# A change to a kernel

A Trainium2 kernel in Tile for eight cores. Each change is traced through the code before it is run; then its result is given, and at the end why.

## The inputs

From the reference program:

~~~python
kernel_name = 'mk_seq_preln_d2_jaxref_r4_504046'
~~~

The reference program's inputs, by name, type and shape, before any split over the cores:

~~~text
L0_attn_y_all: bfloat16 [4, 2048, 256]
L0_attn_Wq: bfloat16 [64, 256]
L0_attn_bq: bfloat16 [64]
L0_attn_Wk: bfloat16 [64, 256]
L0_attn_bk: bfloat16 [64]
L0_attn_Wv: bfloat16 [64, 256]
L0_attn_bv: bfloat16 [64]
L0_attn_Wo: bfloat16 [256, 64]
L0_attn_bo: bfloat16 [256]
L0_ffn_weight: bfloat16 [256, 256]
L0_ffn_bias: bfloat16 [256]
L1_attn_W_Q: bfloat16 [256, 256]
L1_attn_W_K: bfloat16 [256, 256]
L1_attn_W_V: bfloat16 [256, 256]
L1_attn_W_O: bfloat16 [256, 256]
L1_ffn_W_r: bfloat16 [256, 256]
L1_ffn_W_k: bfloat16 [256, 256]
L1_ffn_W_v: bfloat16 [256, 256]
L1_ffn_mu_r: bfloat16 [256]
L1_ffn_mu_k: bfloat16 [256]
~~~

## The kernel

This version passes the check below. Parts that the changes do not touch are left out, as marked.

~~~python
import heapq
from contextlib import ExitStack
import ml_dtypes
import numpy as np
from concourse import bass, mybir
from concourse.libnrt import ArmIdentity, get_dma_mask_from_physical
BF = mybir.dt.bfloat16
F32 = mybir.dt.float32
ALU = mybir.AluOpType
AF = mybir.ActivationFunctionType
AX = mybir.AxisListType
TS = [256] * 8
NCH = len(TS)
BASE = [sum(TS[:i]) for i in range(NCH)]
KBS = [(c, o) for c in range(NCH) for o in range(TS[c] // 128)]
FAST = 4
BIG = 76.0
LSTAG = [0, 7000, 7000, 8000, 9000, 9000, 10000, 10000]
def run(streams):
    done, started, heap, seq = {}, {}, [], 0
    pend = dict(streams)
    while pend or heap:
        for nm in list(pend):
            fn, deps, dt = pend[nm]
            if all((d[2:] in started) if d.startswith("s:") else (d in done) for d in deps):
                t0 = max([0] + [started[d[2:]] if d.startswith("s:") else done[d] for d in deps]) + dt
                started[nm] = t0
                heapq.heappush(heap, (t0, seq, nm, fn()))
                seq += 1
                del pend[nm]
        t, _, nm, g = heapq.heappop(heap)
        try:
            dt = next(g)
            heapq.heappush(heap, (t + dt, seq, nm, g))
            seq += 1
        except StopIteration:
            done[nm] = t
def input_shard_spec():
    return {
        "L0_attn_y_all": (("core_a", "core_b"), None, None),
        "L1_attn_W_Q": ("hbm", None),
        "L1_attn_W_K": ("hbm", None),
        "L1_attn_W_V": ("hbm", None),
    }
def _tables():
# ... lines 46 to 49 left out
    for L in sorted(set(TS)):
# ... lines 51 to 62 left out
    t["negtri"] = np.tile(np.where(p[None, :] <= p[:, None], 0.0, -1e30), (1, 4)).astype(bf)
# ... lines 64 to 66 left out
    t["cos"] = np.tile(np.cos(ang).astype(np.float32).T, (8, 1)).astype(bf)
    t["sin"] = np.tile(np.sin(ang).astype(np.float32).T, (8, 1)).astype(bf)
# ... lines 69 to 87 left out
def kernel(tc, ins, outs):
    nc = tc.nc
    dve, act, pool, pe, sp = nc.vector, nc.scalar, nc.gpsimd, nc.tensor, nc.sync
    EP = mybir.EngineType.Pool
    ES = mybir.EngineType.SP
# ... lines 93 to 102 left out
    with ExitStack() as es:
        cp = es.enter_context(tc.sbuf_pool(name="const", bufs=1))
        wp = es.enter_context(tc.sbuf_pool(name="work", bufs=2))
        w1 = es.enter_context(tc.sbuf_pool(name="work1", bufs=2))
        wf_ = es.enter_context(tc.sbuf_pool(name="workf", bufs=8))
        wb_ = es.enter_context(tc.sbuf_pool(name="workb", bufs=16))
        pw = es.enter_context(tc.sbuf_pool(name="pexp", bufs=4))
        dp = es.enter_context(tc.tile_pool(name="dram", bufs=1, space=bass.MemoryType.DRAM))
        psS = es.enter_context(tc.psum_pool(name="psS", bufs=2))
        psA = es.enter_context(tc.psum_pool(name="psA", bufs=1))
        psM = es.enter_context(tc.psum_pool(name="psM", bufs=3))
        def ct(shape, dt, name):
            return cp.tile(shape, dt, name=name)
        def mm():
            return psM.tile([128, 512], F32, name="mm")
        def mmb():
            return psM.tile([128, 1024], BF, name="mmb", tag="mm")
        def tf(n, name):
            return wf_.tile([128, 512], F32, name=name, tag="f")[:, 0:n]
        def tb(n, name):
            return wb_.tile([128, 512], BF, name=name, tag="b")[:, 0:n]
        h_sp = sp.partition_id() % 2
        y = a0["y_all"]
        xin = [ct([128, TS[c] // 128, 256], BF, f"xin{c}") for c in range(NCH)]
        def load_x(c):
            o = TS[c] // 2
            nb = o // 128
            sp.dma_start(out=xin[c][:, 0:nb, :],
                         in_=y[0, bass.ds(h_sp * o + BASE[c], o), :].rearrange("(i p) d -> p i d", p=128))
            sp.dma_start(out=xin[c][:, nb:2 * nb, :],
                         in_=y[0, bass.ds(h_sp * (-o) + (BASE[c] + o), o), :].rearrange("(i p) d -> p i d", p=128))
        def ldw(name, shape, src, e, dt=BF):
            t_ = ct(shape, dt, "raw_" + name)
            e.dma_start(out=t_[:], in_=src)
            return t_
        def wfull(w):
            return w[:, :].rearrange("(i p) d -> p i d", p=128)
# ... lines 140 to 158 left out
        MQ = ct([128, 256], BF, "MQ")
        MK = {}
        for L in sorted(set(TS)):
            MK[L] = ct([128, L // 128, L // 2], BF, f"MK{L}")
        def load_mk(L):
            sp.dma_start(out=MK[L][:], in_=tabs[f"mk{L}"][bass.ds(h_sp, 1), :, :, :].rearrange("o p j q -> p (o j) q"))
# ... lines 165 to 176 left out
        KZ = [ct([128, 8, TS[c]], BF, f"KZ{c}") for c in range(NCH)]
# ... lines 178 to 199 left out
        VA = [ct([128, TS[c] // 128, 8, 17], BF, f"VA{c}") for c in range(NCH)]
        QG0 = [ct([68, TS[c]], BF, f"QG0_{c}") for c in range(NCH)]
        QG1 = [ct([128, TS[c]], BF, f"QG1_{c}") for c in range(NCH)]
        XT = [ct([128, 2, 2, TS[c] // 2], BF, f"XT{c}") for c in range(NCH)]
        XH = [ct([128, 256], F32, f"XH{c}") for c in range(NCH)]
        X2 = [ct([128, TS[c] // 256, 256], F32, f"X2_{c}") for c in range(NCH)]
        CT = [ct([128, TS[c] + 1], BF, f"CT{c}") for c in range(NCH)]
        RC = [ct([128, 2, max(TS[c] // 2 + 1, 129)], BF, f"RC{c}") for c in range(NCH)]
        SBG = [c >= NCH - 2 for c in range(NCH)]
        GB = [ct([128, 8, TS[c]], BF, f"GB{c}") if SBG[c] else dp.tile([8, 128, TS[c]], BF, name=f"GB{c}") for c in range(NCH)]
# ... lines 210 to 226 left out
        def init_chunk(e, c):
            e.memset(KT0[c][64:65, :], 1.0)
            e.memset(V0[c][:, :, 64:65], 1.0)
            e.memset(VA[c][:, :, :, 16:17], 1.0)
            e.memset(QG1[c][0:64, :], 0.0)
# ... lines 232 to 238 left out
        def tr(outap, inap):
            n = inap.shape[0]
            pe.transpose(outap, inap, ident[0:n, 0:n])
        K20 = float(2 ** 20 + 1)
        MAG = float(1.5 * 2 ** 14)
# ... lines 244 to 246 left out
        def prep_l0():
            act.copy(bk0[:], bk0b[:])
            act.copy(bq0[:], bq0b[:])
            act.activation(bq8[:], bq0b[:], AF.Copy, scale=0.125)
            ps = mmb()
            for k in range(2):
                tr(ps[:, k * 128:(k + 1) * 128], wkq[:, k * 128:(k + 1) * 128])
            for k in range(2):
# ... lines 255 to 259 left out
            act.copy(Wo0[0:64, 0:256], ps[0:64, 512:768])
        def prep_l0b():
            act.copy(bvp[:, 64:65], bv0b[:])
            ps = mm()
            pe.matmul(ps[0:65, 0:256], bvp[:], Wo0[0:64, 0:256], start=True, stop=True)
            dve.tensor_tensor(Wo0[64:65, 0:256], ps[64:65, 0:256], bo0b[64:65, :], ALU.add)
            src = f0w[:].rearrange("p i d -> p (i d)")
            q0 = tf(512, "q0")
            q1 = tf(512, "q1")
            q2 = tf(512, "q2")
            fo = tb(512, "fo")
            act.activation(q0, src, AF.Copy, scale=K20)
            dve.tensor_tensor(q1, q0, src, ALU.subtract)
            dve.tensor_tensor(q2, q0, q1, ALU.subtract)
            dve.tensor_scalar(fo, q2, MAG, MAG, ALU.add, ALU.subtract)
            ps = mmb()
            for k in range(2):
                for i in range(2):
                    tr(ps[:, k * 256 + i * 128:k * 256 + (i + 1) * 128], fo[:, i * 256 + k * 128:i * 256 + (k + 1) * 128])
            dve.tensor_scalar(Wf0[:].rearrange("p k d -> p (k d)"), ps[:, 0:512], 448.0, -448.0, ALU.min, ALU.max)
        W1 = {}
        def prep_qkv():
            for nm, raw, sc in (("k", w1k, 1.0), ("q", w1q, 0.25), ("v", w1v, 1.0)):
                ps = mmb()
                for k in range(2):
                    tr(ps[:, k * 128:(k + 1) * 128], raw[:, k * 128:(k + 1) * 128])
                W = ct([128, 2, 128], BF, "W1" + nm)
                act.activation(W[:].rearrange("p k d -> p (k d)"), ps[:, 0:256], AF.Copy, scale=sc)
                W1[nm] = W
                if nm != "v":
                    R = ct([128, 2, 128], BF, "W1r" + nm)
                    s4 = ps[:, 0:256].rearrange("p (kh t d) -> p kh t d", t=2, d=8)
                    d4 = R[:].rearrange("p k (h t d) -> p (k h) t d", t=2, d=8)
                    act.activation(d4[:, :, 0, :], s4[:, :, 1, :], AF.Copy, scale=-sc)
                    act.activation(d4[:, :, 1, :], s4[:, :, 0, :], AF.Copy, scale=sc)
                    W1[nm + "r"] = R
        def tr_full(raw):
            ps = mmb()
            for k in range(2):
                for i in range(2):
                    tr(ps[:, k * 256 + i * 128:k * 256 + (i + 1) * 128], raw[:, i, k * 128:(k + 1) * 128])
            return ps
        WF = {}
        mu = ct([128, 2, 2], F32, "mu")
        omu = ct([128, 2, 2], F32, "omu")
        def prep_f():
# ... lines 306 to 308 left out
            WOT = ct([128, 2, 256], BF, "WOT")
            dve.tensor_copy(WOT[:].rearrange("p k d -> p (k d)"), ps[:, 0:512])
            WF["o"] = WOT
            for nm, raw, mi in (("r", wr, 0), ("k", wk, 1)):
                ps = tr_full(raw)
                A = ct([128, 2, 256], BF, "WA" + nm)
                B = ct([128, 2, 256], BF, "WB" + nm)
# ... lines 316 to 323 left out
        def LN(src, n, tag, engs, odt=BF):
            st = wp.tile([128, n, 6], F32, name=f"st_{tag}{n}")
            mv = wp.tile([128, n, 2], F32, name=f"mv_{tag}{n}")
            rs = wp.tile([128, n], F32, name=f"rs_{tag}{n}")
            o = wf_.tile([128, 512], F32, name="ln_" + tag, tag="f") if odt == F32 else w1.tile([128, n * 256], BF, name=f"ln_{tag}{n}")
            o = o[:, 0:n * 256].rearrange("p (i d) -> p i d", d=256)
            for i in range(n):
                dve.bn_stats(st[:, i, :], src[:, i, :])
                dve.bn_aggr(mv[:, i, :], st[:, i, :])
            pool.tensor_scalar(rs[:], mv[:, :, 1], 1e-5, None, ALU.add)
            pool.tensor_tensor(rs[:], rs[:], nhalf[:, 0:n], ALU.pow)
            if "g" in engs or "a" in engs:
                nb = wp.tile([128, n], F32, name=f"nb_{tag}{n}")
                dve.scalar_tensor_tensor(nb[:], mv[:, :, 0], -1.0, rs[:], ALU.mult, ALU.mult)
            for i in range(n):
                if engs[i] == "v":
                    dve.tensor_scalar(o[:, i, :], src[:, i, :], mv[:, i, 0:1], rs[:, i:i + 1], ALU.subtract, ALU.mult)
                elif engs[i] == "g":
                    pool.tensor_scalar(o[:, i, :], src[:, i, :], rs[:, i:i + 1], nb[:, i:i + 1], ALU.mult, ALU.add)
                else:
                    act.activation(o[:, i, :], src[:, i, :], AF.Identity, bias=nb[:, i:i + 1], scale=rs[:, i:i + 1])
            return o
        def transp(src, n, ps):
            for i in range(n):
                for k in range(2):
                    tr(ps[:, (k * n + i) * 128:(k * n + i + 1) * 128], src[:, i, k * 128:(k + 1) * 128])
        def emit_main(coll):
            semi = [0]
            def newsem():
                semi[0] += 1
                return coll.sems[semi[0] - 1]
            def rank_of(arm):
                return arm.logical % 8
            def target(arm, r):
                return inv[arm.logical - arm.logical % 8 + r]
            def send(arm, dst_rank, dst_ap, src_ap, sem):
                pa = target(arm, dst_rank)
                mask = get_dma_mask_from_physical(arm.pa.phys, pa.phys)
                coll.remote_dma(dst_ap, src_ap, remote_sem=sem, pid=pa.pnc, routing_id=pa.rid, dma_engine_mask=mask)
                return bin(mask).count("1")
            xhs = [newsem() for _ in range(NCH)]
            def L0(c):
                T = TS[c]
                O = T // 2
# ... lines 368 to 370 left out
                x = xin[c]
                xn = LN(x, nb, "a", "va" if fast else "vv")
                yield 2500 if nb == 2 else 4000
                ps = mmb()
                transp(xn, nb, ps)
                xT = w1.tile([128, 2, T], BF, name=f"xT0_{T}")
                dve.tensor_copy(xT[:].rearrange("p k t -> p (k t)"), ps[:, 0:2 * T])
                yield 1000
                pk = mm()
                for k in range(2):
                    pe.matmul(pk[0:64, 0:T], Wkq[:, k, 0:64], xT[:, k, :], start=k == 0, stop=k == 1)
                if fast:
                    act.activation(KT0[c][0:64, :], pk[0:64, 0:T], AF.Identity, bias=bk0[:])
                else:
                    dve.tensor_scalar(KT0[c][0:64, :], pk[0:64, 0:T], bk0[:], None, ALU.add)
                pq = mm()
                for k in range(2):
                    pe.matmul(pq[0:64, 0:O], Wkq[:, k, 64:128], xT[:, k, 0:O], start=k == 0, stop=k == 1)
                if fast:
                    act.activation(QT0[c][0:64, :], pq[0:64, 0:O], AF.Identity, bias=bq8[:], scale=0.125)
                else:
                    dve.tensor_scalar(QT0[c][0:64, :], pq[0:64, 0:O], bq0[:], 0.125, ALU.add, ALU.mult)
                pv = mm()
                for i in range(nb):
                    for k in range(2):
                        pe.matmul(pv[:, i * 64:(i + 1) * 64], xT[:, k, i * 128:(i + 1) * 128], Wv0[:, k, :],
# ... lines 397 to 402 left out
                yield 1500 if nb == 2 else 2200
                sq = w1.tile([64, 768], BF, name="sq0")
                pool.tensor_tensor(sq[:, 0:T], KT0[c][0:64, :], KT0[c][0:64, :], ALU.mult)
                pn = mm()
                pe.matmul(pn[0:65, 0:T], sel0[0:64, :], sq[:, 0:T], start=True, stop=True)
                kl = wp.tile([65, 1], F32, name="kl0")
                if c == 0:
                    dve.reduce_max(km0[c][64:65, :], pn[64:65, 0:T], AX.X)
                    exact0(c, 0)
                else:
                    dve.reduce_max(kl[64:65, :], pn[64:65, 0:T], AX.X)
                    dve.tensor_tensor(km0[c][64:65, :], kl[64:65, :], km0[c - 1][64:65, :], ALU.max)
                    kb_ = wp.tile([65, 1], F32, name="kb0")
                    dve.tensor_scalar(kb_[64:65, :], km0[c][64:65, :], -1.0 / 16, BIG, ALU.mult, ALU.add)
                    pool.tensor_tensor(sq[:, 512:512 + O], QT0[c][0:64, :], QT0[c][0:64, :], ALU.mult)
                    pn2 = mm()
                    pe.matmul(pn2[0:65, 0:O], sel0[0:64, :], sq[:, 512:512 + O], start=True, stop=True)
                    dve.tensor_scalar(QT0[c][64:65, :], pn2[64:65, 0:O], -4.0, kb_[64:65, :], ALU.mult, ALU.add)
                yield 2000
                kbs = [kb for kb in KBS if kb[0] <= c]
                per = 512 // O
                av = mm()
                for g0 in range(0, len(kbs), per):
                    grp = kbs[g0:g0 + per]
                    S = mm()
                    for s, (cc, j) in enumerate(grp):
                        st = s == 0
                        if cc == c:
                            pe.matmul(S[:, s * O:(s + 1) * O], ident[:], MK[T][:, j, :], start=st, stop=False, skip_group_check=True)
                            st = False
                        pe.matmul(S[:, s * O:(s + 1) * O], KT0[cc][:, j * 128:(j + 1) * 128], QT0[c][:], start=st, stop=True,
                                  skip_group_check=True)
                    P = tb(512, "P0")
                    act.activation(P[:, 0:len(grp) * O], S[:, 0:len(grp) * O], AF.Exp)
                    for s, (cc, j) in enumerate(grp):
                        pe.matmul(av[0:65, 0:O], V0[cc][:, j, :], P[:, s * O:(s + 1) * O],
                                  start=(g0 + s == 0), stop=(g0 + s == len(kbs) - 1))
                    yield 900 if g0 + per < len(kbs) else 1700
                cx = wp.tile([65, 256], BF, name="cx0")
# ... lines 442 to 444 left out
                    dve.tensor_copy(cx[:, 0:O], av[0:65, 0:O])
                x1 = w1.tile([128, no, 256], F32, name=f"x1_{no}")
                for i in range(no):
                    po = mm()
                    pe.matmul(po[:, 0:257], cx[:, i * 128:(i + 1) * 128], Wo0[:], start=True, stop=True)
                    rc_ = wp.tile([128, 1], F32, name="rc0")
                    dve.reciprocal(rc_[:], po[:, 256:257])
# ... lines 452 to 454 left out
                xf = LN(x1, no, "b", ("a" if fast else "v") * no, F32).rearrange("p i d -> p (i d)")
                W = no * 256
                yield 2500
                qd, qe, xq = tf(W, "qd"), tf(W, "qe"), tb(W, "xq")
                dve.scalar_tensor_tensor(qd, xf, K20, xf, ALU.mult, ALU.subtract)
                dve.scalar_tensor_tensor(qe, xf, K20, qd, ALU.mult, ALU.subtract)
                dve.tensor_scalar(xq, qe, MAG, MAG, ALU.add, ALU.subtract)
                yield 1300 if no == 1 else 2000
                ps = mmb()
                transp(xq.rearrange("p (i d) -> p i d", d=256), no, ps)
                xqT = tb(2 * O, "xqT")
                dve.tensor_scalar(xqT, ps[:, 0:2 * O], 448.0, -448.0, ALU.min, ALU.max)
                yield 900
                pf = mm()
                for i in range(no):
                    for k in range(2):
                        pe.matmul(pf[:, i * 256:(i + 1) * 256], xqT[:, k * O + i * 128:k * O + (i + 1) * 128], Wf0[:, k, :],
# ... lines 472 to 474 left out
                yield 1000
                xn2 = LN(X2[c], no, "c", ("a" if fast else "v") * no)
                yield 2300
                ps = mmb()
                transp(xn2, no, ps)
                xs = tb(2 * O, "xs")
                if fast:
                    act.copy(xs, ps[:, 0:2 * O])
                else:
# ... lines 484 to 498 left out
                        coll.wait_inc(xhs[c], 16, acquire=[XH[c][0:1, :]], expected_ns=1500)
                yield 2200
            def exact0(c, t):
                pe_ = mm()
                pe.matmul(pe_[:, 0:256], ident[:], MQ[:], start=True, stop=False)
                pe.matmul(pe_[:, 0:256], QT0[c][0:64, 0:128], KT0[c][0:64, :], start=False, stop=True)
                m0_ = wp.tile([128, 1], F32, name="m0_")
                dve.tensor_reduce(mn0[:, 64:65], pe_[:, 0:256], AX.X, ALU.max, negate=True)
                pm_ = mm()
                pe.matmul(pm_[0:65, 0:128], mn0[:], ident[:], start=True, stop=True)
                dve.tensor_copy(QT0[c][64:65, 0:128], pm_[64:65, 0:128])
            def P1(c):
                T = TS[c]
                xt = XT[c]
                psl = slice(BASE[c], BASE[c] + T)
                nb = T // 128
                fast = c < FAST
                def proj(w):
                    ps = mm()
                    for k in range(2):
                        pe.matmul(ps[:, 0:T], W1[w][:, k, :], xt[:, :, k, :], start=k == 0, stop=k == 1)
                    return ps[:, 0:T]
                def rope(a, b):
                    t1, t2 = tb(T, "t1"), tb(T, "t2")
                    dve.tensor_tensor(t1, proj(a), cosT[:, psl], ALU.mult)
                    dve.tensor_tensor(t2, proj(b), sinT[:, psl], ALU.mult)
                    return t1, t2
                t1, t2 = rope("k", "kr")
                kr = tb(T, "krot")
                dve.tensor_tensor(kr, t1, t2, ALU.add)
                yield 1500
                for j in range(4):
# ... lines 531 to 540 left out
                dve.tensor_tensor(QG0[c][0:64, :], t1[0:64, :], t2[0:64, :], ALU.add)
                dve.tensor_tensor(QG1[c][64:128, :], t1[64:128, :], t2[64:128, :], ALU.add)
                yield 1500
                pv = mm()
                for i in range(nb):
                    sl, bi = (i * 128) // (T // 2), (i * 128) % (T // 2)
                    for k in range(2):
# ... lines 548 to 552 left out
                else:
                    dve.tensor_copy(VA[c][:, :, :, 0:16], vsrc)
                yield 700
                ksq, qsq = tb(T, "ksq"), tb(T, "qsq")
                pool.tensor_tensor(ksq, kr, kr, ALU.mult)
                pk = mm()
                pe.matmul(pk[0:68, 0:T], sel1[:], ksq, start=True, stop=True)
                yield 600
                if c == 0:
# ... lines 562 to 567 left out
                kl = wp.tile([68, 1], F32, name="kl1")
                dve.reduce_max(kl[:], pk[0:68, 0:T], AX.X)
                dve.tensor_tensor(km1[c][:], kl[:], km1[c - 1][:], ALU.max)
                kb_ = wp.tile([68, 1], F32, name="kb1")
                dve.tensor_scalar(kb_[:], km1[c][:], -1.0 / 8, BIG, ALU.mult, ALU.add)
                pool.tensor_tensor(qsq[0:64, :], QG0[c][0:64, :], QG0[c][0:64, :], ALU.mult)
                pool.tensor_tensor(qsq[64:128, :], QG1[c][64:128, :], QG1[c][64:128, :], ALU.mult)
                pq = mm()
                pe.matmul(pq[0:68, 0:T], sel1[:], qsq, start=True, stop=True)
                if fast:
                    act.activation(QG0[c][64:68, :], pq[64:68, 0:T], AF.Identity, bias=kb_[64:68, :], scale=-2.0)
# ... lines 579 to 582 left out
            def exact1(c, t):
                last = BASE[c] // 128 + t
                mx = None
                for kb in range(last + 1):
                    kc, ki = KBS[kb]
                    ko = ki * 128
                    S = psS.tile([128, 1024], F32, name="S")
                    for g in range(2):
# ... lines 591 to 593 left out
                        Q = QG0[c] if g == 0 else QG1[c]
# ... lines 595 to 598 left out
                    mb = wp.tile([128, 8], F32, name="mx")
# ... lines 600 to 602 left out
                    else:
                        m2 = wp.tile([128, 8], F32, name="mx2")
                        dve.tensor_tensor(m2[:], mx[:], mb[:], ALU.max)
                        mx = m2
                dve.tensor_scalar(mxn[:, 64:68], mx[:, 0:4], -1.0, None, ALU.mult)
                dve.tensor_scalar(mxn[:, 0:4], mx[:, 4:8], -1.0, None, ALU.mult)
                pm = mm()
                pe.matmul(pm[0:68, 0:128], mxn[:], ident[:], start=True, stop=True)
                dve.tensor_copy(QG0[c][64:68, t * 128:(t + 1) * 128], pm[64:68, 0:128])
                dve.tensor_copy(QG1[c][0:4, t * 128:(t + 1) * 128], pm[0:4, 0:128])
            def A1(c):
                T = TS[c]
                nqb = T // 128
                b0 = BASE[c] // 128
                cb = w1.tile([128, nqb, 128], BF, name=f"cb{nqb}")
# ... lines 618 to 620 left out
                def unit(av, kb, h0, ob, first):
# ... lines 622 to 627 left out
                    Q = QG0[c] if g == 0 else QG1[c]
                    S = psS.tile([128, 1024], F32, name="S")
# ... lines 630 to 636 left out
                    P = pw.tile([128, 1024], BF, name="P", tag="P")
                    P3 = P[:].rearrange("p (i q) -> p i q", i=hp)
                    act.activation(P3[:, :, 0:w], S[:].rearrange("p (i q) -> p i q", i=hp)[:, :, 0:w], AF.Exp)
                    for i in range(hp):
                        for qb in range(off // 128, nqb):
                            o = ob(h0 + i, qb)
                            pe.matmul(av[:, o:o + 17], P3[:, i, qb * 128 - off:(qb + 1) * 128 - off], VA[kc][:, ki, h0 + i, :],
                                      start=(first and i == 0 and qb == 0),
                                      stop=(kb == nkb - 1), skip_group_check=True)
                def finish(av, s):
                    a4 = av[:].rearrange("p (b d) -> p b d", d=17)
                    dve.tensor_copy(SUM1[:, c, s, :], a4[:, :, 16])
                    rc_ = wp.tile([128, 16], F32, name="rc1")
                    dve.reciprocal(rc_[:], SUM1[:, c, s, :])
                    H = 4 if T == 512 else 8
                    dst = cb[:].rearrange("p q (g h d) -> p g q h d", h=H, d=16)[:, s if T == 512 else 0]
                    dve.tensor_tensor(dst, a4[:, :, 0:16].rearrange("p (q h) d -> p q h d", h=H),
                                      rc_[:].rearrange("p (q h o) -> p q h o", h=H, o=1).broadcast_to([128, 16 // H, H, 16]), ALU.mult)
                if T == 512:
                    for g in range(2):
                        av = psA.tile([128, 272], F32, name="av")
# ... lines 658 to 662 left out
                else:
                    av = psA.tile([128, 272], F32, name="av")
# ... lines 665 to 667 left out
                            yield 930
                    finish(av, 0)
                    dve.tensor_copy(SUM1[:, c, 1, :], SUM1[:, c, 0, :])
                ps = mmb()
                for qb in range(nqb):
                    tr(ps[:, qb * 128:(qb + 1) * 128], cb[:, qb, :])
                if c > 0:
# ... lines 675 to 677 left out
                O = T // 2
# ... lines 679 to 686 left out
            def F(c):
                T = TS[c]
                O = T // 2
                no = O // 128
                n3 = no + 1
                W = no * 256
                x3 = w1.tile([128, n3, 256], F32, name=f"x3_{n3}")
                po = mm()
                for i in range(no):
                    for s in range(2):
                        pe.matmul(po[:, i * 256:(i + 1) * 256], RC[c][:, s, 1 + i * 128:1 + (i + 1) * 128], WF["o"][:, s, :],
                                  start=(i == 0 and s == 0), stop=s == 1, skip_group_check=True)
                ph = mm()
                for s in range(2):
                    pe.matmul(ph[:, 0:256], RC[c][:, s, 0:128], WF["o"][:, s, :], start=s == 0, stop=s == 1)
                dve.tensor_tensor(x3[:, 0:no, :].rearrange("p i d -> p (i d)"), po[:, 0:W], X2[c][:].rearrange("p i d -> p (i d)"), ALU.add)
                dve.tensor_tensor(x3[:, no, :], ph[:, 0:256], XH[c][:], ALU.add)
                yield 1200
                xn = LN(x3, n3, "d", "v" * n3)
                yield 3300
                ps = mmb()
                transp(xn, n3, ps)
                xt = wp.tile([128, 2, O + 1], BF, name=f"xt3_{O}")
                p4 = ps[:, 0:2 * n3 * 128].rearrange("p (k t) -> p k t", k=2)
                dve.tensor_copy(xt[:, :, 1:O + 1], p4[:, :, 0:O])
                dve.tensor_copy(xt[:, :, 0:1], p4[:, :, O:O + 1])
                yield 1200
                pk = mm()
                for fb in range(2):
                    n = 0
                    for A, o in (("kA", 1), ("kB", 0)):
                        for k in range(2):
                            pe.matmul(pk[:, fb * O:(fb + 1) * O], WF[A][:, k, fb * 128:(fb + 1) * 128], xt[:, k, o:o + O],
                                      start=(fb == 0 and n == 0), stop=n == 3, skip_group_check=True)
                            n += 1
                rk, k2 = tb(2 * O, "rk"), tb(2 * O, "k2")
                dve.tensor_scalar(rk, pk[:, 0:2 * O], 0.0, None, ALU.max)
                dve.tensor_tensor(k2, rk, rk, ALU.mult)
                yield 1600
                pr = mm()
                for i in range(no):
                    n = 0
                    for A, o in (("rA", 1), ("rB", 0)):
                        for k in range(2):
                            pe.matmul(pr[:, i * 256:(i + 1) * 256], xt[:, k, o + i * 128:o + (i + 1) * 128], WF[A][:, k, :],
                                      start=(i == 0 and n == 0), stop=n == 3, skip_group_check=True)
                            n += 1
                th, u, ot = tf(W, "th"), tf(W, "u"), tb(W, "ot")
                act.activation(th, pr[:, 0:W], AF.Tanh, scale=0.5)
                yield 1000
                pv = mm()
                for i in range(no):
                    for fb in range(2):
                        pe.matmul(pv[:, i * 256:(i + 1) * 256], k2[:, fb * O + i * 128:fb * O + (i + 1) * 128], WF["v"][:, fb, :],
                                  start=(i == 0 and fb == 0), stop=fb == 1, skip_group_check=True)
                dve.scalar_tensor_tensor(u, th, 1.0, pv[:, 0:W], ALU.add, ALU.mult)
                dve.tensor_tensor(ot, u, x3[:, 0:no, :].rearrange("p i d -> p (i d)"), ALU.add)
                yield 1500
                sem = newsem()
                for arm in tc.SwitchCoreId([EP, ES], n=128):
# ... lines 747 to 762 left out
            def once(fn):
                fn()
                yield 100
            def init_rest():
                for c in range(1, NCH):
                    init_chunk(dve, c)
            run(dict(
# ... lines 770 to 772 left out
                + [(f"L{c}", (lambda c=c: L0(c), [f"s:L{c - 1}"] if c else ["W0"], LSTAG[c])) for c in range(NCH)]
                + [(f"P{c}", (lambda c=c: P1(c), [f"L{c}", "W1"], 0)) for c in range(NCH)]
                + [(f"A{c}", (lambda c=c: A1(c), [f"P{c}"] + ([f"A{c - 1}"] if c else []), 300)) for c in range(NCH)]
                + [(f"F{c}", (lambda c=c: F(c), [f"A{c}", "WF"], 2500)) for c in range(NCH)]))
        shared = [t_[:] for t_ in XT + XH + RC + GB]
        with tc.collective(replica_groups=[list(range(8))], sems=4 * NCH, shared_outs=shared) as coll:
            emit_main(coll)
~~~

## The check

Each version is built for the chip and then run in the instruction-level simulator with its race detector on. The run must end, and the outputs must be finite and agree with the reference within bounds. A version can fail by a data race, a semaphore race, a deadlock, NaN or inf, wrong values, a read of memory that it has not written, or a refusal by the build. The simulator fills memory that was never written with NaN and refuses most reads of bytes that still belong to an earlier tile. Tile gives a tile its slot at its first write; tiles of one tag take their slots in the order in which the code first writes them, while other ready work may be reordered; a deadlock over slots is found when the kernel is built.

## Change 1, to the kernel above

~~~diff
--- before.py
+++ after.py
@@ -15,7 +15,8 @@
 KBS = [(c, o) for c in range(NCH) for o in range(TS[c] // 128)]
 FAST = 4
 BIG = 76.0
-LSTAG = [0, 7000, 7000, 8000, 9000, 9000, 10000, 10000]
+LSTAG = [0, 8000, 8000, 8000, 8000, 8000, 8000, 8000]
+FDEF = [4, 5, 5, 6, 6, 6, 7, 7]
 def run(streams):
     done, started, heap, seq = {}, {}, [], 0
     pend = dict(streams)
@@ -104,23 +105,34 @@
         cp = es.enter_context(tc.sbuf_pool(name="const", bufs=1))
         wp = es.enter_context(tc.sbuf_pool(name="work", bufs=2))
         w1 = es.enter_context(tc.sbuf_pool(name="work1", bufs=2))
-        wf_ = es.enter_context(tc.sbuf_pool(name="workf", bufs=8))
-        wb_ = es.enter_context(tc.sbuf_pool(name="workb", bufs=16))
         pw = es.enter_context(tc.sbuf_pool(name="pexp", bufs=4))
         dp = es.enter_context(tc.tile_pool(name="dram", bufs=1, space=bass.MemoryType.DRAM))
         psS = es.enter_context(tc.psum_pool(name="psS", bufs=2))
         psA = es.enter_context(tc.psum_pool(name="psA", bufs=1))
-        psM = es.enter_context(tc.psum_pool(name="psM", bufs=3))
+        psL = es.enter_context(tc.psum_pool(name="psL", bufs=2))
+        psP = es.enter_context(tc.psum_pool(name="psP", bufs=1))
         def ct(shape, dt, name):
             return cp.tile(shape, dt, name=name)
-        def mm():
-            return psM.tile([128, 512], F32, name="mm")
-        def mmb():
-            return psM.tile([128, 1024], BF, name="mmb", tag="mm")
-        def tf(n, name):
-            return wf_.tile([128, 512], F32, name=name, tag="f")[:, 0:n]
-        def tb(n, name):
-            return wb_.tile([128, 512], BF, name=name, tag="b")[:, 0:n]
+        def psum(stream):
+            pl = psL if stream == "L" else psP
+            def mm():
+                return pl.tile([128, 512], F32, name="mm" + stream, tag="mm")
+            def mmb():
+                return pl.tile([128, 1024], BF, name="mmb" + stream, tag="mm")
+            return mm, mmb
+        def scratch(stream, nf, nb_):
+            pf = es.enter_context(tc.sbuf_pool(name="f" + stream, bufs=nf))
+            pb = es.enter_context(tc.sbuf_pool(name="b" + stream, bufs=nb_))
+            def tf(n, name):
+                return pf.tile([128, 512], F32, name=name + stream, tag="f")[:, 0:n]
+            def tb(n, name):
+                return pb.tile([128, 512], BF, name=name + stream, tag="b")[:, 0:n]
+            return tf, tb
+        mmL, mmbL = psum("L")
+        mmP, mmbP = psum("P")
+        tfL, tbL = scratch("L", 4, 6)
+        tfP, tbP = scratch("P", 1, 10)
+        tfF, tbF = scratch("F", 2, 4)
         h_sp = sp.partition_id() % 2
         y = a0["y_all"]
         xin = [ct([128, TS[c] // 128, 256], BF, f"xin{c}") for c in range(NCH)]
@@ -248,7 +260,7 @@
             act.copy(bk0[:], bk0b[:])
             act.copy(bq0[:], bq0b[:])
             act.activation(bq8[:], bq0b[:], AF.Copy, scale=0.125)
-            ps = mmb()
+            ps = mmbL()
             for k in range(2):
                 tr(ps[:, k * 128:(k + 1) * 128], wkq[:, k * 128:(k + 1) * 128])
             for k in range(2):
@@ -260,19 +272,19 @@
             act.copy(Wo0[0:64, 0:256], ps[0:64, 512:768])
         def prep_l0b():
             act.copy(bvp[:, 64:65], bv0b[:])
-            ps = mm()
+            ps = mmL()
             pe.matmul(ps[0:65, 0:256], bvp[:], Wo0[0:64, 0:256], start=True, stop=True)
             dve.tensor_tensor(Wo0[64:65, 0:256], ps[64:65, 0:256], bo0b[64:65, :], ALU.add)
             src = f0w[:].rearrange("p i d -> p (i d)")
-            q0 = tf(512, "q0")
-            q1 = tf(512, "q1")
-            q2 = tf(512, "q2")
-            fo = tb(512, "fo")
+            q0 = tfL(512, "q0")
+            q1 = tfL(512, "q1")
+            q2 = tfL(512, "q2")
+            fo = tbL(512, "fo")
             act.activation(q0, src, AF.Copy, scale=K20)
             dve.tensor_tensor(q1, q0, src, ALU.subtract)
             dve.tensor_tensor(q2, q0, q1, ALU.subtract)
             dve.tensor_scalar(fo, q2, MAG, MAG, ALU.add, ALU.subtract)
-            ps = mmb()
+            ps = mmbL()
             for k in range(2):
                 for i in range(2):
                     tr(ps[:, k * 256 + i * 128:k * 256 + (i + 1) * 128], fo[:, i * 256 + k * 128:i * 256 + (k + 1) * 128])
@@ -280,7 +292,7 @@
         W1 = {}
         def prep_qkv():
             for nm, raw, sc in (("k", w1k, 1.0), ("q", w1q, 0.25), ("v", w1v, 1.0)):
-                ps = mmb()
+                ps = mmbP()
                 for k in range(2):
                     tr(ps[:, k * 128:(k + 1) * 128], raw[:, k * 128:(k + 1) * 128])
                 W = ct([128, 2, 128], BF, "W1" + nm)
@@ -294,7 +306,7 @@
                     act.activation(d4[:, :, 1, :], s4[:, :, 0, :], AF.Copy, scale=sc)
                     W1[nm + "r"] = R
         def tr_full(raw):
-            ps = mmb()
+            ps = mmbP()
             for k in range(2):
                 for i in range(2):
                     tr(ps[:, k * 256 + i * 128:k * 256 + (i + 1) * 128], raw[:, i, k * 128:(k + 1) * 128])
@@ -325,7 +337,7 @@
             st = wp.tile([128, n, 6], F32, name=f"st_{tag}{n}")
             mv = wp.tile([128, n, 2], F32, name=f"mv_{tag}{n}")
             rs = wp.tile([128, n], F32, name=f"rs_{tag}{n}")
-            o = wf_.tile([128, 512], F32, name="ln_" + tag, tag="f") if odt == F32 else w1.tile([128, n * 256], BF, name=f"ln_{tag}{n}")
+            o = tfL(512, "ln_" + tag) if odt == F32 else w1.tile([128, n * 256], BF, name=f"ln_{tag}{n}")
             o = o[:, 0:n * 256].rearrange("p (i d) -> p i d", d=256)
             for i in range(n):
                 dve.bn_stats(st[:, i, :], src[:, i, :])
@@ -361,6 +373,7 @@
                 mask = get_dma_mask_from_physical(arm.pa.phys, pa.phys)
                 coll.remote_dma(dst_ap, src_ap, remote_sem=sem, pid=pa.pnc, routing_id=pa.rid, dma_engine_mask=mask)
                 return bin(mask).count("1")
+            lastF = []
             xhs = [newsem() for _ in range(NCH)]
             def L0(c):
                 T = TS[c]
@@ -371,26 +384,26 @@
                 x = xin[c]
                 xn = LN(x, nb, "a", "va" if fast else "vv")
                 yield 2500 if nb == 2 else 4000
-                ps = mmb()
+                ps = mmbL()
                 transp(xn, nb, ps)
                 xT = w1.tile([128, 2, T], BF, name=f"xT0_{T}")
                 dve.tensor_copy(xT[:].rearrange("p k t -> p (k t)"), ps[:, 0:2 * T])
                 yield 1000
-                pk = mm()
+                pk = mmL()
                 for k in range(2):
                     pe.matmul(pk[0:64, 0:T], Wkq[:, k, 0:64], xT[:, k, :], start=k == 0, stop=k == 1)
                 if fast:
                     act.activation(KT0[c][0:64, :], pk[0:64, 0:T], AF.Identity, bias=bk0[:])
                 else:
                     dve.tensor_scalar(KT0[c][0:64, :], pk[0:64, 0:T], bk0[:], None, ALU.add)
-                pq = mm()
+                pq = mmL()
                 for k in range(2):
                     pe.matmul(pq[0:64, 0:O], Wkq[:, k, 64:128], xT[:, k, 0:O], start=k == 0, stop=k == 1)
                 if fast:
                     act.activation(QT0[c][0:64, :], pq[0:64, 0:O], AF.Identity, bias=bq8[:], scale=0.125)
                 else:
                     dve.tensor_scalar(QT0[c][0:64, :], pq[0:64, 0:O], bq0[:], 0.125, ALU.add, ALU.mult)
-                pv = mm()
+                pv = mmL()
                 for i in range(nb):
                     for k in range(2):
                         pe.matmul(pv[:, i * 64:(i + 1) * 64], xT[:, k, i * 128:(i + 1) * 128], Wv0[:, k, :],
@@ -403,7 +416,7 @@
                 yield 1500 if nb == 2 else 2200
                 sq = w1.tile([64, 768], BF, name="sq0")
                 pool.tensor_tensor(sq[:, 0:T], KT0[c][0:64, :], KT0[c][0:64, :], ALU.mult)
-                pn = mm()
+                pn = mmL()
                 pe.matmul(pn[0:65, 0:T], sel0[0:64, :], sq[:, 0:T], start=True, stop=True)
                 kl = wp.tile([65, 1], F32, name="kl0")
                 if c == 0:
@@ -415,16 +428,16 @@
                     kb_ = wp.tile([65, 1], F32, name="kb0")
                     dve.tensor_scalar(kb_[64:65, :], km0[c][64:65, :], -1.0 / 16, BIG, ALU.mult, ALU.add)
                     pool.tensor_tensor(sq[:, 512:512 + O], QT0[c][0:64, :], QT0[c][0:64, :], ALU.mult)
-                    pn2 = mm()
+                    pn2 = mmL()
                     pe.matmul(pn2[0:65, 0:O], sel0[0:64, :], sq[:, 512:512 + O], start=True, stop=True)
                     dve.tensor_scalar(QT0[c][64:65, :], pn2[64:65, 0:O], -4.0, kb_[64:65, :], ALU.mult, ALU.add)
                 yield 2000
                 kbs = [kb for kb in KBS if kb[0] <= c]
                 per = 512 // O
-                av = mm()
+                av = mmL()
                 for g0 in range(0, len(kbs), per):
                     grp = kbs[g0:g0 + per]
-                    S = mm()
+                    S = mmL()
                     for s, (cc, j) in enumerate(grp):
                         st = s == 0
                         if cc == c:
@@ -432,7 +445,7 @@
                             st = False
                         pe.matmul(S[:, s * O:(s + 1) * O], KT0[cc][:, j * 128:(j + 1) * 128], QT0[c][:], start=st, stop=True,
                                   skip_group_check=True)
-                    P = tb(512, "P0")
+                    P = tbL(512, "P0")
                     act.activation(P[:, 0:len(grp) * O], S[:, 0:len(grp) * O], AF.Exp)
                     for s, (cc, j) in enumerate(grp):
                         pe.matmul(av[0:65, 0:O], V0[cc][:, j, :], P[:, s * O:(s + 1) * O],
@@ -445,7 +458,7 @@
                     dve.tensor_copy(cx[:, 0:O], av[0:65, 0:O])
                 x1 = w1.tile([128, no, 256], F32, name=f"x1_{no}")
                 for i in range(no):
-                    po = mm()
+                    po = mmL()
                     pe.matmul(po[:, 0:257], cx[:, i * 128:(i + 1) * 128], Wo0[:], start=True, stop=True)
                     rc_ = wp.tile([128, 1], F32, name="rc0")
                     dve.reciprocal(rc_[:], po[:, 256:257])
@@ -455,17 +468,17 @@
                 xf = LN(x1, no, "b", ("a" if fast else "v") * no, F32).rearrange("p i d -> p (i d)")
                 W = no * 256
                 yield 2500
-                qd, qe, xq = tf(W, "qd"), tf(W, "qe"), tb(W, "xq")
+                qd, xq = tfL(W, "qd"), tbL(W, "xq")
                 dve.scalar_tensor_tensor(qd, xf, K20, xf, ALU.mult, ALU.subtract)
-                dve.scalar_tensor_tensor(qe, xf, K20, qd, ALU.mult, ALU.subtract)
-                dve.tensor_scalar(xq, qe, MAG, MAG, ALU.add, ALU.subtract)
+                dve.scalar_tensor_tensor(qd, xf, K20, qd, ALU.mult, ALU.subtract)
+                dve.tensor_scalar(xq, qd, MAG, MAG, ALU.add, ALU.subtract)
                 yield 1300 if no == 1 else 2000
-                ps = mmb()
+                ps = mmbL()
                 transp(xq.rearrange("p (i d) -> p i d", d=256), no, ps)
-                xqT = tb(2 * O, "xqT")
+                xqT = tbL(2 * O, "xqT")
                 dve.tensor_scalar(xqT, ps[:, 0:2 * O], 448.0, -448.0, ALU.min, ALU.max)
                 yield 900
-                pf = mm()
+                pf = mmL()
                 for i in range(no):
                     for k in range(2):
                         pe.matmul(pf[:, i * 256:(i + 1) * 256], xqT[:, k * O + i * 128:k * O + (i + 1) * 128], Wf0[:, k, :],
@@ -475,9 +488,9 @@
                 yield 1000
                 xn2 = LN(X2[c], no, "c", ("a" if fast else "v") * no)
                 yield 2300
-                ps = mmb()
+                ps = mmbL()
                 transp(xn2, no, ps)
-                xs = tb(2 * O, "xs")
+                xs = tbL(2 * O, "xs")
                 if fast:
                     act.copy(xs, ps[:, 0:2 * O])
                 else:
@@ -499,12 +512,12 @@
                         coll.wait_inc(xhs[c], 16, acquire=[XH[c][0:1, :]], expected_ns=1500)
                 yield 2200
             def exact0(c, t):
-                pe_ = mm()
+                pe_ = mmL()
                 pe.matmul(pe_[:, 0:256], ident[:], MQ[:], start=True, stop=False)
                 pe.matmul(pe_[:, 0:256], QT0[c][0:64, 0:128], KT0[c][0:64, :], start=False, stop=True)
                 m0_ = wp.tile([128, 1], F32, name="m0_")
                 dve.tensor_reduce(mn0[:, 64:65], pe_[:, 0:256], AX.X, ALU.max, negate=True)
-                pm_ = mm()
+                pm_ = mmL()
                 pe.matmul(pm_[0:65, 0:128], mn0[:], ident[:], start=True, stop=True)
                 dve.tensor_copy(QT0[c][64:65, 0:128], pm_[64:65, 0:128])
             def P1(c):
@@ -514,17 +527,17 @@
                 nb = T // 128
                 fast = c < FAST
                 def proj(w):
-                    ps = mm()
+                    ps = mmP()
                     for k in range(2):
                         pe.matmul(ps[:, 0:T], W1[w][:, k, :], xt[:, :, k, :], start=k == 0, stop=k == 1)
                     return ps[:, 0:T]
                 def rope(a, b):
-                    t1, t2 = tb(T, "t1"), tb(T, "t2")
+                    t1, t2 = tbP(T, "t1"), tbP(T, "t2")
                     dve.tensor_tensor(t1, proj(a), cosT[:, psl], ALU.mult)
                     dve.tensor_tensor(t2, proj(b), sinT[:, psl], ALU.mult)
                     return t1, t2
                 t1, t2 = rope("k", "kr")
-                kr = tb(T, "krot")
+                kr = tbP(T, "krot")
                 dve.tensor_tensor(kr, t1, t2, ALU.add)
                 yield 1500
                 for j in range(4):
@@ -541,7 +554,7 @@
                 dve.tensor_tensor(QG0[c][0:64, :], t1[0:64, :], t2[0:64, :], ALU.add)
                 dve.tensor_tensor(QG1[c][64:128, :], t1[64:128, :], t2[64:128, :], ALU.add)
                 yield 1500
-                pv = mm()
+                pv = mmP()
                 for i in range(nb):
                     sl, bi = (i * 128) // (T // 2), (i * 128) % (T // 2)
                     for k in range(2):
@@ -553,9 +566,9 @@
                 else:
                     dve.tensor_copy(VA[c][:, :, :, 0:16], vsrc)
                 yield 700
-                ksq, qsq = tb(T, "ksq"), tb(T, "qsq")
+                ksq, qsq = tbP(T, "ksq"), tbP(T, "qsq")
                 pool.tensor_tensor(ksq, kr, kr, ALU.mult)
-                pk = mm()
+                pk = mmP()
                 pe.matmul(pk[0:68, 0:T], sel1[:], ksq, start=True, stop=True)
                 yield 600
                 if c == 0:
@@ -572,7 +585,7 @@
                 dve.tensor_scalar(kb_[:], km1[c][:], -1.0 / 8, BIG, ALU.mult, ALU.add)
                 pool.tensor_tensor(qsq[0:64, :], QG0[c][0:64, :], QG0[c][0:64, :], ALU.mult)
                 pool.tensor_tensor(qsq[64:128, :], QG1[c][64:128, :], QG1[c][64:128, :], ALU.mult)
-                pq = mm()
+                pq = mmP()
                 pe.matmul(pq[0:68, 0:T], sel1[:], qsq, start=True, stop=True)
                 if fast:
                     act.activation(QG0[c][64:68, :], pq[64:68, 0:T], AF.Identity, bias=kb_[64:68, :], scale=-2.0)
@@ -606,7 +619,7 @@
                         mx = m2
                 dve.tensor_scalar(mxn[:, 64:68], mx[:, 0:4], -1.0, None, ALU.mult)
                 dve.tensor_scalar(mxn[:, 0:4], mx[:, 4:8], -1.0, None, ALU.mult)
-                pm = mm()
+                pm = mmP()
                 pe.matmul(pm[0:68, 0:128], mxn[:], ident[:], start=True, stop=True)
                 dve.tensor_copy(QG0[c][64:68, t * 128:(t + 1) * 128], pm[64:68, 0:128])
                 dve.tensor_copy(QG1[c][0:4, t * 128:(t + 1) * 128], pm[0:4, 0:128])
@@ -637,13 +650,20 @@
                     P = pw.tile([128, 1024], BF, name="P", tag="P")
                     P3 = P[:].rearrange("p (i q) -> p i q", i=hp)
                     act.activation(P3[:, :, 0:w], S[:].rearrange("p (i q) -> p i q", i=hp)[:, :, 0:w], AF.Exp)
-                    for i in range(hp):
-                        for qb in range(off // 128, nqb):
-                            o = ob(h0 + i, qb)
-                            pe.matmul(av[:, o:o + 17], P3[:, i, qb * 128 - off:(qb + 1) * 128 - off], VA[kc][:, ki, h0 + i, :],
-                                      start=(first and i == 0 and qb == 0),
-                                      stop=(kb == nkb - 1), skip_group_check=True)
+                    def avs():
+                        for i in range(hp):
+                            for qb in range(off // 128, nqb):
+                                o = ob(h0 + i, qb)
+                                pe.matmul(av[:, o:o + 17], P3[:, i, qb * 128 - off:(qb + 1) * 128 - off], VA[kc][:, ki, h0 + i, :],
+                                          start=(first and i == 0 and qb == 0),
+                                          stop=(kb == nkb - 1), skip_group_check=True)
+                    avq.append(avs)
+                    if len(avq) > 2:
+                        avq.pop(0)()
+                avq = []
                 def finish(av, s):
+                    while avq:
+                        avq.pop(0)()
                     a4 = av[:].rearrange("p (b d) -> p b d", d=17)
                     dve.tensor_copy(SUM1[:, c, s, :], a4[:, :, 16])
                     rc_ = wp.tile([128, 16], F32, name="rc1")
@@ -668,7 +688,7 @@
                             yield 930
                     finish(av, 0)
                     dve.tensor_copy(SUM1[:, c, 1, :], SUM1[:, c, 0, :])
-                ps = mmb()
+                ps = mmbP()
                 for qb in range(nqb):
                     tr(ps[:, qb * 128:(qb + 1) * 128], cb[:, qb, :])
                 if c > 0:
@@ -691,12 +711,15 @@
                 n3 = no + 1
                 W = no * 256
                 x3 = w1.tile([128, n3, 256], F32, name=f"x3_{n3}")
-                po = mm()
+                po = mmP()
                 for i in range(no):
                     for s in range(2):
-                        pe.matmul(po[:, i * 256:(i + 1) * 256], RC[c][:, s, 1 + i * 128:1 + (i + 1) * 128], WF["o"][:, s, :],
+                        m_ = pe.matmul(po[:, i * 256:(i + 1) * 256], RC[c][:, s, 1 + i * 128:1 + (i + 1) * 128], WF["o"][:, s, :],
                                   start=(i == 0 and s == 0), stop=s == 1, skip_group_check=True)
-                ph = mm()
+                        if lastF and i == 0 and s == 0:
+                            tc.add_manual_dep(m_.ins, lastF[-1].ins.name,
+                                              mybir.DependencyInfo(mybir.DependencyClass.NoSync, mybir.DependencyReason.DATA), reason="order")
+                ph = mmP()
                 for s in range(2):
                     pe.matmul(ph[:, 0:256], RC[c][:, s, 0:128], WF["o"][:, s, :], start=s == 0, stop=s == 1)
                 dve.tensor_tensor(x3[:, 0:no, :].rearrange("p i d -> p (i d)"), po[:, 0:W], X2[c][:].rearrange("p i d -> p (i d)"), ALU.add)
@@ -704,14 +727,14 @@
                 yield 1200
                 xn = LN(x3, n3, "d", "v" * n3)
                 yield 3300
-                ps = mmb()
+                ps = mmbP()
                 transp(xn, n3, ps)
                 xt = wp.tile([128, 2, O + 1], BF, name=f"xt3_{O}")
                 p4 = ps[:, 0:2 * n3 * 128].rearrange("p (k t) -> p k t", k=2)
                 dve.tensor_copy(xt[:, :, 1:O + 1], p4[:, :, 0:O])
                 dve.tensor_copy(xt[:, :, 0:1], p4[:, :, O:O + 1])
                 yield 1200
-                pk = mm()
+                pk = mmP()
                 for fb in range(2):
                     n = 0
                     for A, o in (("kA", 1), ("kB", 0)):
@@ -719,11 +742,11 @@
                             pe.matmul(pk[:, fb * O:(fb + 1) * O], WF[A][:, k, fb * 128:(fb + 1) * 128], xt[:, k, o:o + O],
                                       start=(fb == 0 and n == 0), stop=n == 3, skip_group_check=True)
                             n += 1
-                rk, k2 = tb(2 * O, "rk"), tb(2 * O, "k2")
+                rk, k2 = tbF(2 * O, "rk"), tbF(2 * O, "k2")
                 dve.tensor_scalar(rk, pk[:, 0:2 * O], 0.0, None, ALU.max)
                 dve.tensor_tensor(k2, rk, rk, ALU.mult)
                 yield 1600
-                pr = mm()
+                pr = mmP()
                 for i in range(no):
                     n = 0
                     for A, o in (("rA", 1), ("rB", 0)):
@@ -731,16 +754,17 @@
                             pe.matmul(pr[:, i * 256:(i + 1) * 256], xt[:, k, o + i * 128:o + (i + 1) * 128], WF[A][:, k, :],
                                       start=(i == 0 and n == 0), stop=n == 3, skip_group_check=True)
                             n += 1
-                th, u, ot = tf(W, "th"), tf(W, "u"), tb(W, "ot")
+                th, ot = tfF(W, "th"), tbF(W, "ot")
                 act.activation(th, pr[:, 0:W], AF.Tanh, scale=0.5)
                 yield 1000
-                pv = mm()
+                pv = mmP()
                 for i in range(no):
                     for fb in range(2):
-                        pe.matmul(pv[:, i * 256:(i + 1) * 256], k2[:, fb * O + i * 128:fb * O + (i + 1) * 128], WF["v"][:, fb, :],
+                        m_ = pe.matmul(pv[:, i * 256:(i + 1) * 256], k2[:, fb * O + i * 128:fb * O + (i + 1) * 128], WF["v"][:, fb, :],
                                   start=(i == 0 and fb == 0), stop=fb == 1, skip_group_check=True)
-                dve.scalar_tensor_tensor(u, th, 1.0, pv[:, 0:W], ALU.add, ALU.mult)
-                dve.tensor_tensor(ot, u, x3[:, 0:no, :].rearrange("p i d -> p (i d)"), ALU.add)
+                lastF.append(m_)
+                dve.scalar_tensor_tensor(th, th, 1.0, pv[:, 0:W], ALU.add, ALU.mult)
+                dve.tensor_tensor(ot, th, x3[:, 0:no, :].rearrange("p i d -> p (i d)"), ALU.add)
                 yield 1500
                 sem = newsem()
                 for arm in tc.SwitchCoreId([EP, ES], n=128):
@@ -773,7 +797,7 @@
                 + [(f"L{c}", (lambda c=c: L0(c), [f"s:L{c - 1}"] if c else ["W0"], LSTAG[c])) for c in range(NCH)]
                 + [(f"P{c}", (lambda c=c: P1(c), [f"L{c}", "W1"], 0)) for c in range(NCH)]
                 + [(f"A{c}", (lambda c=c: A1(c), [f"P{c}"] + ([f"A{c - 1}"] if c else []), 300)) for c in range(NCH)]
-                + [(f"F{c}", (lambda c=c: F(c), [f"A{c}", "WF"], 2500)) for c in range(NCH)]))
+                + [(f"F{c}", (lambda c=c: F(c), [f"A{c}", "WF"] + ([f"F{c - 1}"] if c else []) + ([f"s:A{FDEF[c]}"] if FDEF[c] > c else []), 2500)) for c in range(NCH)]))
         shared = [t_[:] for t_ in XT + XH + RC + GB]
         with tc.collective(replica_groups=[list(range(8))], sems=4 * NCH, shared_outs=shared) as coll:
             emit_main(coll)
~~~

### Trace

1. Hunks, in order.
- Constants: `LSTAG` becomes 8000 after chunk 0; `FDEF` is new.
- Pools: `workf`(8) and `workb`(16) become `fL`4/`bL`6, `fP`1/`bP`10, `fF`2/`bF`4. `psM`(3) becomes `psL`(2) and `psP`(1).
- Preparation, LN, L0, exact0: renames to the L pools; `prep_qkv` and `tr_full` go to `mmbP`.
- L0: `qe` folds into `qd`.
- P1 and exact1: renames to P.
- A1: `avs` closures queued in `avq`, drained in `finish`.
- F: P banks, F scratch, a manual order through `lastF`, `u` folded into `th`.
- Stream table: F waits on `F{c-1}` done and `s:A{FDEF[c]}` started.

2. Stagger. Every chunk has T=256, O=128, per=4. Up to the attention, L0 yields 2500+1000+1500+2000 = 7000. Groups number ceil(2(c+1)/4): 1 for c=0 and 1, 2 for c=2, 4 for c=6 and 7. For c=6 the attention emits from 7000 to 9700, and `cx` is copied at 11400. Chunk c+1 starts at 8000, takes its first `mmbL` at 10500 and its `av` at 15000. So no two `av` tiles overlap in emission.

3. PSUM space. `psS` has two [128,1024] F32 tiles, 4 KiB each, so 4 banks; `psA` 1, `psL` 2, `psP` 1. The sum is 8 banks, which the Trainium skill gives as the whole PSUM. `mm` (512 F32) and `mmb` (1024 BF) are both 2 KiB.

4. Can `psL` with 2 slots lock? Within one group the writes go S, then `av` through `P0`. `S = mmL()` of group 2 needs the first S back; `act.activation(P[...], S[...], AF.Exp)` frees it, and that depends on nothing later. While `av` of c=6 is held (7000 to 11400), chunk 7 writes only `ps = mmbL()` at 10500, read at once by `dve.tensor_copy(xT...)`. That copy needs an `xT` slot: two in w1, the holder two chunks back being earlier code. In `exact0`, `pn` is read by `reduce_max` first; `pe_` is then read before `pm_`. In the tail, `po`, `ps` and `pf` hold no dependence on a later mmL tile in the printed lines. One slot beside `av` suffices.

5. Can `psP` with 1 slot lock? In F, `po` is written, then `ph`, and only then `dve.tensor_tensor(x3[:, 0:no, :]...po...)` reads `po`. `ph`'s first write needs `po` released. The reader of `po` needs only `po`, `X2[c]` and the x3 slot, none of which waits for `ph`; so the add may be scheduled before the `ph` matmuls. No cycle: a stall of PE only.

6. P1 holds `pk` over `yield 600`. Another stream's `mmP` tile may come in code between its write and `dve.reduce_max(kl[:], pk...)`. That tile waits for the reduction, which needs `pk` and a `kl1` slot (2 of them, held by earlier chunks). The reduction does not read the intruder. For c=0 the reader is in lines 562 to 567, left out. `exact1`'s `pm` would follow or wait in the same manner; its inputs printed here do not produce `pk`. Within `rope`, each `proj` is consumed by its multiply before the next `proj` is called.

7. Scratch counts. `tfL`: q0, q1, q2 take 3 of 4 in preparation; per L0 only `ln_b` and `qd`, alive for at most 2500 against an 8000 stagger. `tbL`: one `P0` per group, then xq, xqT, xs; each is consumed without needing a later one. `tbP`: t1, t2, krot, a second pair, ksq and qsq make 7 of 10. `tbF`: rk, k2, ot are 3 of 4; `tfF` has one `th` per F, and F is serial. `tfP` is named but unused in printed code. SBUF goes from 16+16 = 32 KiB to at most 8+6+2+10+4+4 = 34 KiB: small growth.

8. In-place arithmetic. `scalar_tensor_tensor(qd, xf, K20, qd, mult, subtract)` gives xf·K20 − qd per element, what `qe` held; output and second input coincide exactly, so each element is read before its own write. The split-port hazard the Trainium skill describes concerns a single-source op with partial overlap; this op has two tensor inputs. `xq` then reads `qd`. `th` likewise becomes (th+1)·pv, and `ot` reads `th`. Only one input, pv, is in PSUM, which VectorE allows.

9. A1's queue. Units 1 and 2 append; unit 3 appends and pops unit 1. At most three P tiles are alive before the pop, against `pw` with 4. When unit 4 writes its P, units 2 and 3 are pending and unit 1's matmuls are already in code. The closure captures P3, off, kb, h0, first and av of its own call, so there is no late binding across units. `avq = []` runs before any unit call. The order is FIFO, so the one `start=True` matmul is still first in the bank. That matters because the Trainium skill says such a matmul clears the bank's bits across the written quadrants. `finish` drains before `a4` is read, so nothing of the last two units is missing. `psA` has one slot; A{c} follows A{c-1} done, whose `finish` has read `av`. Part of `unit` is left out; the printed names suffice here.

10. Manual order. F(c) attaches `m_.ins` to the name `lastF[-1].ins.name`. The later instruction is passed as the object, the earlier by name, which reads as "m_ depends on the earlier one". Taken the other way, the pv matmul of F(c-1) would wait on `po` of F(c), which needs pv's only slot: a cycle. The object-plus-name form, and the intent of an order between adjacent F streams, fit the first reading. Both run on TensorE, where matmuls keep program order, so NoSync suffices; data edges are tracked apart from it. `lastF` is complete when F(c) starts, since `F{c-1}` is done.

11. Stream table. F0 waits for the start of A4, F1 and F2 for A5, F3 to F5 for A6, F6 for A7; F7 has `7 > 7` false. No A depends on F, so `run` cannot empty its heap with work pending. X2, XH and RC are per chunk, so the delay overwrites nothing. Each `newsem` remains a fresh semaphore, and all cores share one emission order, so a changed order moves the indices alike.

12. Leftover names. `tb`, `tf`, `mm`, `mmb` and `psM` no longer exist in kernel scope; every printed use is renamed. Gaps in `prep_f`, `exact1` and `unit` cannot be read here.

13. Weighing. No certain fault appears. The riskiest accesses are `ph` against `po` in the single `psP` slot, closed by the independent add that reads `po`, and the manual edge's direction, closed only by the form of its arguments. A slot deadlock would be the first failure if either reading is wrong; the forecast is a pass.

Verdict before the run: it passes the check (chance of passing: 76 in 100).

### Result

The version passed the check.

## Why change 1 passed

A near version deadlocked:

~~~text
concourse.bass_interp.DeadlockException: Deadlock detected!
Tile mmP_10515 (needed by I-10516, InstMatmult from kernel.py::759) is waiting for a slot of tag 'mm' of pool 'psP' (bufs=1); all of that tag's slots are held by mmP_10510.
Tile uF_10483 (needed by I-10513, InstTensorScalarPtr from kernel.py::761) is waiting for a slot of tag 'f' of pool 'fF' (bufs=2); all of that tag's slots are held by thF_10482, thF_10491.
Tile cb2_13477 (needed by I-14235, InstTensorTensor from kernel.py::672) is waiting for a slot of tag 'cb2' (without tag= or offset=, a tile's tag is its name) of pool 'work1' (bufs=2); all of that tag's slots are held by cb2_10242, cb2_11665.
[cut]
~~~

From that version to this one (the hunks that bear on the fault; 2 others are left out):

~~~diff
--- before.py
+++ after.py
@@ -374,4 +374,5 @@
                 coll.remote_dma(dst_ap, src_ap, remote_sem=sem, pid=pa.pnc, routing_id=pa.rid, dma_engine_mask=mask)
                 return bin(mask).count("1")
+            lastF = []
             xhs = [newsem() for _ in range(NCH)]
             def L0(c):
@@ -714,6 +715,9 @@
                 for i in range(no):
                     for s in range(2):
-                        pe.matmul(po[:, i * 256:(i + 1) * 256], RC[c][:, s, 1 + i * 128:1 + (i + 1) * 128], WF["o"][:, s, :],
+                        m_ = pe.matmul(po[:, i * 256:(i + 1) * 256], RC[c][:, s, 1 + i * 128:1 + (i + 1) * 128], WF["o"][:, s, :],
                                   start=(i == 0 and s == 0), stop=s == 1, skip_group_check=True)
+                        if lastF and i == 0 and s == 0:
+                            tc.add_manual_dep(m_.ins, lastF[-1].ins.name,
+                                              mybir.DependencyInfo(mybir.DependencyClass.NoSync, mybir.DependencyReason.DATA), reason="order")
                 ph = mmP()
                 for s in range(2):
@@ -751,5 +755,5 @@
                                       start=(i == 0 and n == 0), stop=n == 3, skip_group_check=True)
                             n += 1
-                th, u, ot = tfF(W, "th"), tfF(W, "u"), tbF(W, "ot")
+                th, ot = tfF(W, "th"), tbF(W, "ot")
                 act.activation(th, pr[:, 0:W], AF.Tanh, scale=0.5)
                 yield 1000
@@ -757,8 +761,9 @@
                 for i in range(no):
                     for fb in range(2):
-                        pe.matmul(pv[:, i * 256:(i + 1) * 256], k2[:, fb * O + i * 128:fb * O + (i + 1) * 128], WF["v"][:, fb, :],
+                        m_ = pe.matmul(pv[:, i * 256:(i + 1) * 256], k2[:, fb * O + i * 128:fb * O + (i + 1) * 128], WF["v"][:, fb, :],
                                   start=(i == 0 and fb == 0), stop=fb == 1, skip_group_check=True)
-                dve.scalar_tensor_tensor(u, th, 1.0, pv[:, 0:W], ALU.add, ALU.mult)
-                dve.tensor_tensor(ot, u, x3[:, 0:no, :].rearrange("p i d -> p (i d)"), ALU.add)
+                lastF.append(m_)
+                dve.scalar_tensor_tensor(th, th, 1.0, pv[:, 0:W], ALU.add, ALU.mult)
+                dve.tensor_tensor(ot, th, x3[:, 0:no, :].rearrange("p i d -> p (i d)"), ALU.add)
                 yield 1500
                 sem = newsem()
@@ -793,5 +798,5 @@
                 + [(f"P{c}", (lambda c=c: P1(c), [f"L{c}", "W1"], 0)) for c in range(NCH)]
                 + [(f"A{c}", (lambda c=c: A1(c), [f"P{c}"] + ([f"A{c - 1}"] if c else []), 300)) for c in range(NCH)]
-                + [(f"F{c}", (lambda c=c: F(c), [f"A{c}", "WF"] + ([f"s:A{FDEF[c]}"] if FDEF[c] > c else []), 2500)) for c in range(NCH)]))
+                + [(f"F{c}", (lambda c=c: F(c), [f"A{c}", "WF"] + ([f"F{c - 1}"] if c else []) + ([f"s:A{FDEF[c]}"] if FDEF[c] > c else []), 2500)) for c in range(NCH)]))
         shared = [t_[:] for t_ in XT + XH + RC + GB]
         with tc.collective(replica_groups=[list(range(8))], sems=4 * NCH, shared_outs=shared) as coll:
~~~

The tightest place is the F scratch beside the single `psP` bank. F takes `th` from `fF`, which has two slots, and holds it across `yield 1000` until `pv` has been combined with it and, in this version, until `ot` has read it.

In the near version no F waited for another. By `FDEF` as printed here, F1 and F2 share their last gate, the start of A5, and F3 to F5 share the start of A6, so such streams are emitted in lockstep. Two `th` tiles then filled `fF` before either `u` was written. The message shows it: uF_10483, needed by I-10513, waits on thF_10482 and thF_10491. I-10513 is the `scalar_tensor_tensor` that reads `pv`, so mmP_10510, likely that `pv`, kept the only `psP` slot from the other matmul. The `cb2` wait is likely downstream.

The deciding rule, from the message and the code: a tile keeps its slot until its last reader, and that reader needed a third slot. Now `dve.scalar_tensor_tensor(th, th, 1.0, pv[:, 0:W], ALU.add, ALU.mult)` needs none, and `[f"F{c - 1}"]` makes F serial in emission, with the `lastF` edge adding an order between adjacent F. Folding alone might not suffice with three in lockstep: a third `pr` could hold `psP` while its `th` waits for a slot (not run). No run shows which line alone is enough.

On a chip. No chip run of this version is shown, and a pass in the simulator leaves that open.

The trace in hindsight. Step 7 decided it with "`tfF` has one `th` per F, and F is serial", backed by step 1's reading of the stream table and step 10's "since `F{c-1}` is done". Step 13 ranked `ph` against `po` and the edge's direction higher, though the near run jammed at `u` and `pv`. The recount agrees: 8 banks, 32 against at most 34 KiB, `cx` at 11400 against the next `av` at 15000.

Step 10's argument order was inferred from form; the pass settles that it makes no cycle. Step 7's second pair of `tbP` tiles, step 6's reader for c=0 and step 9's `unit` rested partly on left-out lines, and the pass shows no deadlock there.

To carry over. When scratch is split into small per-stream pools, count how many streams of that kind can be in emission at once, and whether each holds one slot while needing a second from the same tag; in-place reuse and a dependence on the previous stream are what to look for.
